# A change to a kernel

A Trainium2 kernel in Tile for eight cores. Each change is traced through the code before it is run; then its result is given, and at the end why.

## The inputs

From the reference program:

~~~python
kernel_name = 'mk_early_fusion_d1_tok_img768_r4_5a510f'
~~~

The reference program's inputs, by name, type and shape, before any split over the cores:

~~~text
x: bfloat16 [32, 3, 96, 96]
txt: bfloat16 [32, 77, 192]
L0_tok_offset_w: bfloat16 [512, 3, 16, 16]
L0_tok_offset_b: bfloat16 [512]
L0_tok_dconv_w: bfloat16 [192, 3, 16, 16]
L0_tok_bn_gamma: bfloat16 [192]
L0_tok_bn_beta: bfloat16 [192]
L0_attn_W_qkv: bfloat16 [192, 576]
L0_attn_b_qkv: bfloat16 [576]
L0_ffn_slots: bfloat16 [64, 192]
L0_ffn_scale: bfloat16 [64]
L0_ffn_fc1_weight: bfloat16 [64, 192, 768]
L0_ffn_fc1_bias: bfloat16 [64, 768]
L0_ffn_fc2_weight: bfloat16 [64, 768, 192]
L0_ffn_fc2_bias: bfloat16 [64, 192]
L0_ffn_norm_weight: bfloat16 [192]
~~~

## The kernel

This version passes the check below.

~~~python
import numpy as np
import ml_dtypes
import concourse.bass as bass
from concourse import mybir
BF = mybir.dt.bfloat16
F32 = mybir.dt.float32
I32 = mybir.dt.int32
ACT = mybir.ActivationFunctionType
ALU = mybir.AluOpType
AX = mybir.AxisListType
ENG = mybir.EngineType
GROUPS = [list(range(8))]
CORES = ("core_a", "core_b", "hbm")
NB = 4
R = 2
XP = 100
TXT = 77
IMG = 36
T = IMG + TXT
D = 192
EPS = 1e-5
LOGEXP = "natural_log_exp_and_others"
GELU = "gelu_and_others"
def input_shard_spec():
    return {
        "x": (CORES, None, None, None),
        "txt": (CORES, None, None),
        "L0_ffn_fc1_weight": (CORES, None, None),
        "L0_ffn_fc1_bias": (CORES, None),
        "L0_ffn_fc2_weight": (CORES, None, None),
        "L0_ffn_fc2_bias": (CORES, None),
    }
C_ID, C_MASK, C_SEL, C_NSEL, C_PERM = 0, 128, 128 + T, 128 + T + 96, 128 + T + 192
C_END = C_PERM + T + 1
def _constants():
    real = np.array([(i % 6) * 6 + i // 6 for i in range(IMG)] + list(range(IMG, T)))
    t, s = real[:, None], real[None, :]
    mask = np.where(s >= t, np.float32(0.99) ** np.maximum(s - t, 0).astype(np.float32), 0.0) / np.sqrt(np.float32(D))
    c = np.zeros((128, C_END), dtype=np.float32)
    c[:, :128] = np.eye(128)
    c[:T, C_MASK:C_MASK + T] = mask
    for b in range(NB):
        for ho in range(6):
            for q in range(4):
                c[b * 32 + ho * 4 + q, C_SEL + q * 24 + ho * 4 + b] = 1.0
    c[:, C_NSEL:C_NSEL + 96] = -c[:, C_SEL:C_SEL + 96]
    c[np.arange(T), C_PERM + real] = 1.0
    return c.astype(ml_dtypes.bfloat16)
def kernel(tc, ins, outs):
    nc = tc.nc
    V, S, P, G = nc.vector, nc.scalar, nc.tensor, nc.gpsimd
    out = outs[0]
    x, txt = ins["x"], ins["txt"]
    consts_d = nc.inline_tensor(_constants(), name="consts")
    with tc.tile_pool(name="sb", bufs=1) as sb, \
            tc.tile_pool(name="wk", bufs=4) as wk, \
            tc.tile_pool(name="ps", bufs=1, space=bass.MemoryType.PSUM) as ps, \
            tc.manual_schedule(engines={ENG.Activation, ENG.DVE, ENG.PE, ENG.SP, ENG.Pool}):
        def bank(n=512, dt=F32, parts=128, name="t"):
            return ps.tile([parts, n], dt, name=name, tag="t", bufs=3)
        def one(tag, n=512, parts=128):
            return ps.tile([parts, n], F32, name=tag, tag=tag)
        S.preload_act_table_set(LOGEXP)
        cst = sb.tile([128, C_END], BF, name="cst")
        nc.scalar.dma_start(out=cst[:, 0:128], in_=consts_d[:, 0:128])
        ow = sb.tile([128, 4, 768], BF, name="ow")
        for i, eng in enumerate((nc.sync, nc.scalar)):
            eng.dma_start(out=ow[:, 2 * i:2 * i + 2, :],
                          in_=ins["L0_tok_offset_w"][i * 256:(i + 1) * 256].rearrange("(q o) c h w -> o q (c h w)", q=2))
        ident = cst[:, 0:128]
        mask = cst[:T, C_MASK:C_MASK + T]
        sel = cst[:, C_SEL:C_SEL + 96]
        nsel = cst[:, C_NSEL:C_NSEL + 96]
        perm = cst[:T, C_PERM:C_PERM + T + 1]
        st = sb.tile([128, 3, 768], BF, name="st")
        V.memset(st[:, 0:2], 0.0)
        G.memset(st[:, 2:3], 0.0)
        for b in range(NB):
            eng = (nc.sync, G)[b % 2]
            p0 = b * 32
            xb = x[b].rearrange("c h w -> c (h w)")
            src = bass.AP(tensor=xb.tensor, offset=xb[0:1, 2 * 96:2 * 96 + 1].offset, ap=[[384, 22], [9216, 3], [1, 768]])
            eng.dma_start(out=st[p0 + 1:p0 + 23], in_=src)
        xe = x.rearrange("b c h w -> b c (h w)")
        nc.sync.dma_start(out=st[0:128:32, :, 192:768], in_=xe[:, :, 0:576])
        G.dma_start(out=st[23:128:32, :, 0:576], in_=xe[:, :, 90 * 96:96 * 96])
        zt = sb.tile([128, 512], BF, name="zt")
        V.memset(zt[:], 0.0)
        owT = sb.tile([97, 8, 512], BF, name="owT")
        nc.sync.dma_start(out=cst[:, 128:], in_=consts_d[:, 128:])
        nc.sync.dma_start(out=owT[96:97, 0, :], in_=ins["L0_tok_offset_b"].rearrange("(a n) -> a n", a=1))
        dw = sb.tile([96, 2, 768], BF, name="dw")
        nc.sync.dma_start(out=dw[:], in_=ins["L0_tok_dconv_w"].rearrange("(h o) c y x -> o h (c y x)", h=2))
        txs = sb.tile([TXT, NB, D], BF, name="txs")
        G.dma_start(out=txs[:], in_=txt.rearrange("b t d -> t b d"))
        slots = sb.tile([64, D], BF, name="slots")
        G.dma_start(out=slots[:], in_=ins["L0_ffn_slots"][:, :])
        sscale = sb.tile([64, 1], BF, name="sscale")
        G.dma_start(out=sscale[:], in_=ins["L0_ffn_scale"].rearrange("(s a) -> s a", a=1))
        wq = sb.tile([97, 2, 576], BF, name="wq")
        nc.sync.dma_start(out=wq[:96], in_=ins["L0_attn_W_qkv"].rearrange("(h p) n -> p h n", h=2))
        nc.sync.dma_start(out=wq[96:97, 0, :], in_=ins["L0_attn_b_qkv"].rearrange("(a n) -> a n", a=1))
        htok = sb.tile([T, NB, D], BF, name="htok")
        nc.sync.dma_start(out=htok[IMG:T], in_=txt.rearrange("b t d -> t b d"))
        gb = sb.tile([96, 2, 2], BF, name="gb")
        nc.sync.dma_start(out=gb[:, 0, :], in_=ins["L0_tok_bn_gamma"].rearrange("(h p) -> p h", h=2))
        nc.sync.dma_start(out=gb[:, 1, :], in_=ins["L0_tok_bn_beta"].rearrange("(h p) -> p h", h=2))
        nw = sb.tile([T, D], BF, name="nw")
        nc.sync.dma_start(out=nw[:], in_=ins["L0_ffn_norm_weight"].rearrange("(a n) -> a n", a=1).to_broadcast([T, D]))
        b2 = sb.tile([8, D], BF, name="b2")
        nc.sync.dma_start(out=b2[:], in_=ins["L0_ffn_fc2_bias"][:, :])
        w1 = sb.tile([97, 8, 2, 768], BF, name="w1")
        w2 = sb.tile([128, 8, 6, D], BF, name="w2")
        nc.sync.dma_start(out=w1[96:97, :, 0, :], in_=ins["L0_ffn_fc1_bias"].rearrange("(a s) n -> a s n", a=1))
        for s in range(8):
            nc.sync.dma_start(out=w1[:96, s], in_=ins["L0_ffn_fc1_weight"][s].rearrange("(h p) o -> p h o", h=2))
        for s in range(8):
            nc.sync.dma_start(out=w2[:, s], in_=ins["L0_ffn_fc2_weight"][s].rearrange("(p j) o -> p j o", j=6))
        epsv = sb.tile([128, 8], F32, name="epsv")
        eps_at = {}
        def const(val):
            if val not in eps_at:
                eps_at[val] = len(eps_at)
                V.memset(epsv[:, eps_at[val]:eps_at[val] + 1], val)
            return eps_at[val]
        SQ = float(np.sqrt(192.0))
        for val in (0.0, -1.0, EPS, EPS * EPS / (1 + EPS), D * EPS, float(np.log(SQ))):
            const(val)
        def rsqrt(dst, src, eps, np_, gain=1.0):
            i, g = const(eps), const(0.0 if gain == 1.0 else float(np.log(gain)))
            S.activation(dst, src, ACT.Ln, bias=epsv[:np_, i:i + 1])
            S.activation(dst, dst, ACT.Exp, scale=-0.5, bias=epsv[:np_, g:g + 1])
        def keep_warm(n, cols=512, tag="sacc0"):
            w = one(tag)
            for _ in range(n):
                P.matmul(w[:, 0:cols], zt[:, 0:128], zt[:, 0:cols], start=True, stop=True, skip_group_check=True)
        ones = sb.tile([T, 128], BF, name="ones")
        V.memset(ones[:], 1.0)
        onef = sb.tile([128, 1], F32, name="onef")
        V.memset(onef[:], 1.0)
        XD = sb.tile([128, 8, 3, XP], BF, name="XD")
        YD = sb.tile([128, 7, 3, XP], BF, name="YD")
        XY = sb.tile([128, 7, 3, XP], BF, name="XY")
        for t_ in (XD, YD):
            f = t_[:].rearrange("p r c w -> p (r c) w")
            V.memset(f[:, :, 0:R], 0.0)
            V.memset(f[:, :, R + 95:XP], 0.0)
        xT = sb.tile([97, 6, 2, 4, 24], BF, name="xT")
        G.memset(xT[96:97, :, 0, 0, :], 1.0)
        ofz = sb.tile([128, 4, 6, 128], BF, name="ofz")
        G.memset(ofz[:], 0.0)
        dwr = sb.tile([96, 2, 768], BF, name="dwr")
        for h in range(2):
            G.tensor_copy(dwr[:, h].rearrange("o (y c x) -> o y c x", c=3, y=16),
                          dw[:, h].rearrange("o (c y x) -> o y c x", c=3, y=16))
        xh = sb.tile([97, 2, NB, T], BF, name="xh")
        G.memset(xh[96:97, 0], 1.0)
        yr = sb.tile([97, 8, 2, 8, NB], BF, name="yr")
        G.memset(yr[96:97, :, 0], 1.0)
        wT = sb.tile([96, 8, D], BF, name="wT")
        qT = sb.tile([96, 2, NB, T], BF, name="qT")
        kT = sb.tile([96, 2, NB, T], BF, name="kT")
        s1 = sb.tile([TXT, 2, NB], F32, name="s1")
        v1 = sb.tile([TXT, NB], F32, name="v1")
        g1 = sb.tile([TXT, NB], F32, name="g1")
        n1 = sb.tile([TXT, NB], F32, name="n1")
        junk = sb.tile([T, D], BF, name="junk")
        xt1 = sb.tile([TXT, NB, D], BF, name="xt1")
        ssq = sb.tile([64, 1], F32, name="ssq")
        sj = sb.tile([64, D], BF, name="sj")
        sl = sb.tile([64, D], BF, name="sl")
        slT = sb.tile([96, 2, 64], BF, name="slT")
        b2a = sb.tile([128, 8], BF, name="b2a")
        b2b = sb.tile([64, 8], BF, name="b2b")
        nws = sb.tile([T, D], BF, name="nws")
        def conv_weights(k4):
            pt = bank(1024, BF)
            for k in range(4):
                for h in range(2):
                    P.transpose(pt[:96, k * 192 + h * 96:k * 192 + h * 96 + 96],
                                dwr[:, h, (k4 * 4 + k) * 96:(k4 * 4 + k + 1) * 96], ident[:96, :96])
            S.copy(wT[:, k4 * 4:k4 * 4 + 4].rearrange("p k o -> p (k o)"), pt[:96, :768])
        def text_stats(b):
            S.activation(junk[:TXT], txs[:, b], ACT.Square, accum_out=s1[:, 1, b:b + 1])
            S.activation(junk[:TXT], txs[:, b], ACT.Copy, accum_out=s1[:, 0, b:b + 1])
        def text_var():
            V.tensor_scalar(n1[:], s1[:, 0], -1.0 / D, None, op0=ALU.mult)
            V.tensor_mul(v1[:], n1[:], n1[:])
            V.scalar_tensor_tensor(v1[:], s1[:, 1], 1.0 / D, v1[:], op0=ALU.mult, op1=ALU.subtract)
            V.tensor_scalar(ssq[:], ssq[:], 1e-10, None, op0=ALU.max)
        def text_rstd():
            rsqrt(g1[:], v1[:], EPS, TXT)
            rsqrt(ssq[:], ssq[:], 0.0, 64)
        def text_bias():
            V.tensor_mul(n1[:], n1[:], g1[:])
            V.tensor_mul(ssq[:], ssq[:], sscale[:])
        def text_norm():
            for b in range(NB):
                S.activation(xt1[:, b], txs[:, b], ACT.Identity, scale=g1[:, b:b + 1], bias=n1[:, b:b + 1])
            S.activation(sl[:], slots[:], ACT.Copy, scale=ssq[:])
            S.mul(nws[:], nw[:], float((1.0 + EPS) ** -0.5))
        def text_transpose():
            pt = bank(1024, BF)
            for h in range(2):
                for b in range(NB):
                    o0 = (h * NB + b) * 78
                    P.transpose(pt[:96, o0:o0 + TXT], xt1[:, b, h * 96:(h + 1) * 96], ident[:TXT, :TXT])
            S.copy(xh[:96, :, :, IMG:T], pt[:96, 0:8 * 78].rearrange("p (h b t) -> p h b t", h=2, b=NB)[:, :, :, 0:TXT])
            pt = bank(1024, BF)
            for h in range(2):
                P.transpose(pt[:96, h * 64:h * 64 + 64], sl[:, h * 96:(h + 1) * 96], ident[:64, :64])
            P.transpose(pt[:, 128:136], b2[:, 0:128], ident[:8, :8])
            P.transpose(pt[:64, 136:144], b2[:, 128:192], ident[:8, :8])
            S.copy(slT[:].rearrange("p h s -> p (h s)"), pt[:96, 0:128])
            S.copy(b2a[:], pt[:, 128:136])
            S.copy(b2b[:], pt[:64, 136:144])
        def text_qk(which):
            dst = (qT, kT)[which]
            for h in range(2):
                pq = bank(NB * TXT, parts=96)
                for c in range(2):
                    kk = 97 - c
                    o0 = which * D + h * 96
                    P.matmul(pq[:], wq[:kk, c, o0:o0 + 96], xh[:kk, c, :, IMG:T], start=c == 0, stop=c == 1)
                S.copy(dst[:, h, :, IMG:T], pq[:].rearrange("p (b t) -> p b t", b=NB))
        keep_warm(5)
        owr = sb.tile([128, 4, 768], BF, name="owr")
        for o in range(4):
            V.tensor_copy(owr[:, o].rearrange("o (y c x) -> o y c x", c=3, y=16),
                          ow[:, o].rearrange("o (c y x) -> o y c x", c=3, y=16))
        owp = []
        for o in range(4):
            owp.append(bank(1024, BF) if o < 3 else ps.tile([128, 1024], BF, name="owp3", tag="off0"))
            for k in range(8):
                P.transpose(owp[o][:96, k * 128:(k + 1) * 128], owr[:, o, k * 96:(k + 1) * 96], ident)
        def offset_weights(o):
            (V.tensor_copy if o % 2 else S.copy)(owT[:96, :, o * 128:(o + 1) * 128],
                                                 owp[o][:96, :].rearrange("p (k o) -> p k o", k=8))
        for o in range(3):
            offset_weights(o)
        def spread(t4):
            return t4[:].rearrange("p w h (y c x) -> p (h y) c w x", y=2, c=3)
        def win(t, r0, c0):
            return t[:, r0:r0 + 4, :, c0:c0 + 96].rearrange("p y c (w x) -> p y c w x", w=6)
        sacc = [one("sacc%d" % i) for i in range(3)]
        def accumulate(pr, first, last, m):
            for wo in range(6):
                for kh in range(2):
                    slot = (wo % 2) * 2 + kh
                    P.matmul(sacc[wo // 2][:96, slot * 96:slot * 96 + 96], pr[:, wo, kh, :], m,
                             start=first and slot == 0, stop=last, skip_group_check=True)
        pr0 = sb.tile([128, 6, 2, 96], BF, name="pr0")
        str_ = st[:].rearrange("p c (r w x) -> p r c w x", r=8, w=6)
        stv = st[:].rearrange("p c (r w) -> p c r w", r=8)
        for k in range(4):
            V.tensor_copy(spread(pr0)[:, k], str_[:, R + k])
        keep_warm(4, tag="off1")
        accumulate(pr0, True, False, sel)
        keep_warm(3, tag="off1")
        offset_weights(3)
        text_stats(0)
        text_stats(1)
        for i in (1, 0, 2):
            (V.tensor_copy if i == 1 else S.copy)(
                xT[:96, 2 * i:2 * i + 2].rearrange("p a b c d -> p (a b c d)"), sacc[i][:96, 0:384])
        V.tensor_sub(YD[:, :, :, R:R + 96].rearrange("p r c w -> p c r w"), stv[:, :, 1:8], stv[:, :, 0:7])
        V.tensor_sub(XD[:, :, :, R:R + 95].rearrange("p r c w -> p c r w"), stv[:, :, :, 1:96], stv[:, :, :, 0:95])
        V.tensor_copy(XD[:, :, :, R - 1:R].rearrange("p r c w -> p c r w"), stv[:, :, :, 0:1])
        V.tensor_scalar(XD[:, :, :, R + 95:R + 96].rearrange("p r c w -> p c r w"), stv[:, :, :, 95:96], -1.0, None, op0=ALU.mult)
        V.tensor_sub(XY[:, :, :, 0:XP - 1], XD[:, 1:8, :, 0:XP - 1], XD[:, 0:7, :, 0:XP - 1])
        offp = [one("off0"), one("off1")]
        d = sb.tile([128, 2, 384], BF, name="d")
        def offsets_out(qo):
            for wo in range(6):
                P.matmul(offp[wo // 4][:, (wo % 4) * 128:(wo % 4 + 1) * 128], ofz[:, qo, wo, :], ident,
                         start=qo == 0 and wo % 4 == 0, stop=qo == 3, skip_group_check=True)
        for qo in range(4):
            pt = bank(144)
            k = 0
            for q in range(4):
                for kh in range(2):
                    kk = 97 if k == 0 else 96
                    P.matmul(pt[:], owT[:kk, k, qo * 128:(qo + 1) * 128], xT[:kk, :, kh, q, :],
                             start=k == 0, stop=k == 7)
                    k += 1
            if qo:
                offsets_out(qo - 1)
            S.copy(ofz[:, qo].rearrange("p w (b h q) -> p w h b q", b=4, h=8)[:, :, 0:6, :, qo],
                   pt[:].rearrange("p (w h b) -> p w h b", w=6, h=6))
        offsets_out(3)
        dv = d[:].rearrange("p y (k w j) -> p y k w j", k=4, w=6)
        for yx in range(2):
            S.copy(dv[:, yx, :, 0:4], offp[0][:, 0:512].rearrange("p (w k j y) -> p y k w j", w=4, k=4, j=16)[:, yx])
            V.tensor_copy(dv[:, yx, :, 4:6], offp[1][:, 0:256].rearrange("p (w k j y) -> p y k w j", w=2, k=4, j=16)[:, yx])
        rp = sb.tile([128, 4, 2, 384], BF, name="rp")
        V.tensor_scalar(rp[:, 0], d[:], 0.0, 1.0, op0=ALU.max, op1=ALU.min)
        V.tensor_scalar(rp[:, 1], d[:], 0.0, -1.0, op0=ALU.min, op1=ALU.max)
        m1 = const(-1.0)
        S.activation(rp[:, 2], d[:], ACT.Relu, bias=epsv[:, m1:m1 + 1])
        S.activation(rp[:, 3], d[:], ACT.Relu, scale=-1.0, bias=epsv[:, m1:m1 + 1])
        far = sb.tile([128, 2], F32, name="far")
        both = sb.tile([128, 2, 384], BF, name="both")
        bjunk = sb.tile([128, 2, 384], BF, name="bjunk")
        bprod = sb.tile([128, 384], BF, name="bprod")
        def far_flags():
            V.tensor_add(both[:], rp[:, 2], rp[:, 3])
            S.activation(bjunk[:], both[:], ACT.Relu, bias=epsv[:, m1:m1 + 1], accum_out=far[:, 1:2])
        def far_both():
            V.tensor_mul(bprod[:], both[:, 0], both[:, 1])
            S.activation(bjunk[:, 0], bprod[:], ACT.Copy, accum_out=far[:, 0:1])
        fs = sb.tile([1, 2], F32, name="fs")
        fi = sb.tile([1, 1], I32, name="fi")
        def far_level():
            pt = bank(2, parts=1)
            P.matmul(pt[:], onef[:], far[:], start=True, stop=True)
            V.tensor_scalar(fs[:], pt[:], 0.0, None, op0=ALU.is_gt)
            V.scalar_tensor_tensor(fi[:], fs[:, 1:2], 2.0, fs[:, 0:1], op0=ALU.mult, op1=ALU.add)
        def text_rest():
            text_stats(2)
            text_stats(3)
            S.activation(sj[:], slots[:], ACT.Square, accum_out=ssq[:])
        gaps = {0: text_rest, 2: lambda: conv_weights(0), 4: lambda: conv_weights(1), 6: far_flags, 7: far_both,
                8: text_var, 9: text_rstd, 12: far_level, 13: lambda: (text_bias(), text_norm())}
        shift = [0, -1, 1, -2]
        wgt = sb.tile([128, 4, 4, 384], BF, name="wgt")
        def cross(i, j):
            return win(XY, R + shift[i], R + shift[j]), wgt[:, i, j, :], (i == 3) != (j == 3)
        def weights(i, j0, j1):
            V.tensor_mul(wgt[:, i, j0:j1], rp[:, j0:j1, 1, :], rp[:, i, 0, :].unsqueeze(1).to_broadcast([128, j1 - j0, 384]))
        def product(eng, term, name):
            img, w, neg = term
            pr = wk.tile([128, 6, 2, 96], BF, name=name, bufs=2 if eng is G else 4)
            wb = w.rearrange("p (k w x) -> p k w x", k=4, w=6).unsqueeze(2).to_broadcast([128, 4, 3, 6, 16])
            eng.tensor_mul(spread(pr), img, wb)
            return pr, nsel if neg else sel
        xs_ = [(win(XD, R, R + shift[j]), rp[:, j, 1, :], j == 3) for j in range(4)]
        ys_ = [(win(YD, R + shift[j], R), rp[:, j, 0, :], j == 3) for j in range(4)]
        on_pool = [ys_[1], ys_[2], ys_[3], cross(1, 2), cross(2, 1)]
        on_vec = [xs_[0], xs_[1], ys_[0], (0, 0, 4), cross(0, 0), cross(0, 1), xs_[2], xs_[3], cross(0, 2), cross(0, 3),
                  (1, 0, 4), (2, 0, 2), cross(1, 0), cross(1, 1), cross(1, 3), (3, 0, 2), cross(2, 0), cross(3, 0), cross(3, 1)]
        tv, tp, n = 0.0, 0.0, 0
        pooled = []
        def feed_pool(count):
            nonlocal tp
            for _ in range(count):
                tp += 2.45
                pooled.append((tp, product(G, on_pool.pop(0), "prp")))
        def drain_pool(now):
            while pooled and pooled[0][0] <= now:
                pr, m = pooled.pop(0)[1]
                accumulate(pr, False, False, m)
        feed_pool(2)
        for item in on_vec:
            if len(item) == 3 and isinstance(item[0], int):
                weights(*item)
                tv += 0.9
                continue
            tv += 0.68
            pr, m = product(V, item, "pr")
            drain_pool(tv)
            accumulate(pr, False, False, m)
            if on_pool and len(pooled) < 2 and (len(on_pool) == 3 or n >= 10):
                feed_pool(1)
            if n in gaps:
                gaps[n]()
            n += 1
        assert not on_pool
        drain_pool(1e9)
        level = nc.values_load(fi[0:1, 0:1], min_val=0, max_val=3)
        with tc.If(level > 0):
            for i in (2, 3):
                weights(i, 2, 4)
            for i in (2, 3):
                for j in (2, 3):
                    pr, m = product(V, cross(i, j), "pr")
                    accumulate(pr, False, i == 3 and j == 3, m)
        sT = sb.tile([96, 6, 2, 4, 24], BF, name="sT")
        for i in range(3):
            (V.tensor_copy if i == 1 else S.copy)(
                sT[:, 2 * i:2 * i + 2].rearrange("p a b c d -> p (a b c d)"), sacc[i][:96, 0:384])
        yp = bank(288, parts=96)
        for h in range(2):
            for k in range(8):
                P.matmul(yp[:, h * 144:(h + 1) * 144], wT[:, k, h * 96:(h + 1) * 96],
                         sT[:, :, k % 2, k // 2, :], start=k == 0, stop=k == 7)
        bst = sb.tile([96, 12], F32, name="bst")
        bsr = sb.tile([96, 8, 12], F32, name="bsr")
        for h in range(2):
            V.bn_stats(bst[:, h * 6:(h + 1) * 6], yp[:, h * 144:(h + 1) * 144])
        text_transpose()
        for which in range(2):
            text_qk(which)
        keep_warm(6, tag="sacc0")
        with tc.collective(replica_groups=GROUPS, shared_outs=[bsr[:]], sems=1) as cc:
            inc = cc.remote_dma_broadcast_einops(bsr[:], bst[:], remote_sem=cc.sems[0], repeat="R p f -> S p R f")
            cc.wait_inc(cc.sems[0], inc, acquire=[bsr[:]])
        mv = sb.tile([96, 2, 2], F32, name="mv")
        for h in range(2):
            V.bn_aggr(mv[:, h], bsr[:, :, h * 6:(h + 1) * 6])
        bsc = sb.tile([96, 2], F32, name="bsc")
        bbi = sb.tile([96, 2], F32, name="bbi")
        rsqrt(bsc[:], mv[:, :, 1], EPS, 96)
        S.preload_act_table_set(GELU)
        V.tensor_mul(bsc[:], bsc[:], gb[:, 0, :])
        V.tensor_mul(bbi[:], mv[:, :, 0], bsc[:])
        V.tensor_sub(bbi[:], gb[:, 1, :], bbi[:])
        hT = sb.tile([96, 2, NB, IMG], BF, name="hT")
        for h in range(2):
            S.activation(hT[:, h].rearrange("p b i -> p i b"), yp[:, h * 144:(h + 1) * 144].rearrange("p (i b) -> p i b", b=NB),
                         ACT.Gelu, bias=bbi[:, h:h + 1], scale=bsc[:, h:h + 1])
        S.preload_act_table_set(LOGEXP)
        NI = NB * IMG
        sm = bank(NI, parts=96)
        for h in range(2):
            P.matmul(sm[:], ones[:96, :96], hT[:, h], start=h == 0, stop=h == 1)
        keep_warm(3, tag="sacc1")
        xc = sb.tile([96, 2, NI], BF, name="xc")
        sq = sb.tile([96, 2, NI], BF, name="sq")
        for h in range(2):
            V.scalar_tensor_tensor(xc[:, h], sm[:], -1.0 / D, hT[:, h].rearrange("p b t -> p (b t)"), op0=ALU.mult, op1=ALU.add)
        V.tensor_mul(sq[:], xc[:], xc[:])
        vr = bank(NI, parts=96)
        for h in range(2):
            P.matmul(vr[:], ones[:96, :96], sq[:, h], start=h == 0, stop=h == 1)
        pt = bank(1024, BF)
        for b in range(NB):
            for h in range(2):
                P.transpose(pt[:IMG, b * D + h * 96:b * D + h * 96 + 96], hT[:, h, b, :], ident[:96, :96])
        keep_warm(2, tag="sacc1")
        rs = sb.tile([96, NI], F32, name="rs")
        rsqrt(rs[:], vr[:], D * EPS, 96, SQ)
        S.copy(htok[0:IMG].rearrange("p b d -> p (b d)"), pt[:IMG, 0:NB * D])
        for h in range(2):
            V.tensor_mul(xh[:96, h, :, 0:IMG], xc[:, h].rearrange("p (b t) -> p b t", b=NB),
                         rs[:].rearrange("p (b t) -> p b t", b=NB))
        for which, dst in ((0, qT), (1, kT)):
            pq = bank(2 * NI, parts=96)
            for h in range(2):
                for c in range(2):
                    kk = 97 - c
                    o0 = which * D + h * 96
                    P.matmul(pq[:, h * NI:(h + 1) * NI], wq[:kk, c, o0:o0 + 96], xh[:kk, c, :, 0:IMG], start=c == 0, stop=c == 1)
            (S.copy if which else V.tensor_copy)(dst[:, :, :, 0:IMG], pq[:].rearrange("p (h b t) -> p h b t", h=2, b=NB))
        pairs = ((0, 1), (2, 3))
        v = sb.tile([T, NB, D], BF, name="v")
        pp = sb.tile([T, NB, T], BF, name="pp")
        for pr2, bs in enumerate(pairs):
            pv = one("sacc%d" % (1 + pr2), 384, T)
            for i, b in enumerate(bs):
                for c in range(2):
                    kk = 97 - c
                    P.matmul(pv[:, i * D:(i + 1) * D], xh[:kk, c, b, :], wq[:kk, c, 384:576], start=c == 0, stop=c == 1)
            scp = bank(2 * T, parts=T)
            for i, b in enumerate(bs):
                for c in range(2):
                    P.matmul(scp[:, i * T:(i + 1) * T], kT[:, c, b, :], qT[:, c, b, :], start=c == 0, stop=c == 1)
            S.copy(v[:, bs[0]:bs[0] + 2].rearrange("p b d -> p (b d)"), pv[:])
            V.tensor_mul(pp[:, bs[0]:bs[0] + 2], scp[:].rearrange("p (b s) -> p b s", b=2),
                         mask.unsqueeze(1).to_broadcast([T, 2, T]))
        h2p = [one("off0", parts=T), one("off1", parts=T)]
        for pr2, bs in enumerate(pairs):
            for i, b in enumerate(bs):
                o = h2p[pr2][:, i * D:(i + 1) * D]
                P.matmul(o, ident[:T, :T], htok[:, b, :], start=True, stop=False)
                P.matmul(o, pp[:, b, :], v[:, b, :], start=False, stop=True)
        keep_warm(8, tag="sacc1")
        h2 = sb.tile([T, NB, D], BF, name="h2")
        st2 = sb.tile([T, NB, 6], F32, name="st2")
        mv2 = sb.tile([T, NB, 2], F32, name="mv2")
        g2 = sb.tile([T, NB], F32, name="g2")
        xn = sb.tile([T, NB, D], BF, name="xn")
        tok = sb.tile([T, NB, D], BF, name="tok")
        nrm = sb.tile([T, NB], F32, name="nrm")
        tokT = sb.tile([96, 2, NB, T], BF, name="tokT")
        def hp(b):
            return h2p[b // 2][:, (b % 2) * D:(b % 2 + 1) * D]
        for bs in pairs:
            for b in bs:
                V.bn_stats(st2[:, b], hp(b))
                V.bn_aggr(mv2[:, b], st2[:, b])
            rsqrt(g2[:, bs[0]:bs[0] + 2], mv2[:, bs[0]:bs[0] + 2, 1], EPS * EPS / (1 + EPS), T)
        for bs in pairs:
            for b in bs:
                V.tensor_scalar(xn[:, b], hp(b), mv2[:, b, 0:1], g2[:, b:b + 1], op0=ALU.subtract, op1=ALU.mult)
                V.tensor_mul(xn[:, b], xn[:, b], nws[:])
                S.activation(junk[:], xn[:, b], ACT.Square, accum_out=nrm[:, b:b + 1])
        lst = [bank(2 * T, parts=64) for _ in range(2)]
        lts = [one("sacc0", 256, T), one("sacc2", 256, T)]
        dm = sb.tile([64, NB], F32, name="dm")
        dg = sb.tile([64, NB, 64], BF, name="dg")
        for pr2, bs in enumerate(pairs):
            bb = slice(bs[0], bs[0] + 2)
            V.tensor_scalar(nrm[:, bb], nrm[:, bb], 1e-10, None, op0=ALU.max)
            rsqrt(nrm[:, bb], nrm[:, bb], 0.0, T)
            pt = bank(1024, BF)
            for i, b in enumerate(bs):
                V.tensor_scalar(tok[:, b], xn[:, b], nrm[:, b:b + 1], None, op0=ALU.mult)
                for h in range(2):
                    o0 = (h * 2 + i) * 114
                    P.transpose(pt[:96, o0:o0 + T], tok[:, b, h * 96:(h + 1) * 96], ident[:T, :T])
            S.copy(tokT[:, :, bb, :], pt[:96, 0:4 * 114].rearrange("p (h b t) -> p h b t", h=2, b=2)[:, :, :, 0:T])
            for c in range(2):
                P.matmul(lst[pr2][:], slT[:, c, :], tokT[:, c, bb, :], start=c == 0, stop=c == 1)
            for b in bs:
                for c in range(2):
                    P.matmul(lts[0][:, b * 64:(b + 1) * 64], tokT[:, c, b, :], slT[:, c, :], start=b == 0 and c == 0, stop=False,
                             skip_group_check=True)
            V.tensor_reduce(dm[:, bb], lst[pr2][:].rearrange("p (b t) -> p b t", b=2), axis=AX.X, op=ALU.max, negate=True)
            V.tensor_mul(dg[:, bb], ident[:64, :64].unsqueeze(1).to_broadcast([64, 2, 64]),
                         dm[:, bb].unsqueeze(2).to_broadcast([64, 2, 64]))
            for b in bs:
                P.matmul(lts[0][:, b * 64:(b + 1) * 64], ones[:64, :T], dg[:, b, :], start=False, stop=b == NB - 1,
                         skip_group_check=True)
            for b in bs:
                for c in range(2):
                    P.matmul(lts[1][:, b * 64:(b + 1) * 64], tokT[:, c, b, :], slT[:, c, :], start=c == 0, stop=c == 1)
        de = sb.tile([T, NB, 64], BF, name="de")
        S.activation(de[:].rearrange("p b s -> p (b s)"), lts[0][:], ACT.Exp)
        dsp = bank(256, parts=96)
        P.matmul(dsp[:], ones[:T, :96], de[:].rearrange("p b s -> p (b s)"), start=True, stop=True)
        yps = bank(512, parts=96)
        for h in range(2):
            for b in range(NB):
                o0 = (h * NB + b) * 64
                P.matmul(yps[:, o0:o0 + 64], xn[:, b, h * 96:(h + 1) * 96], de[:, b, :], start=True, stop=True)
        dsr = sb.tile([96, 256], F32, name="dsr")
        S.activation(dsr[:], dsp[:], ACT.Ln)
        S.activation(dsr[:], dsr[:], ACT.Exp, scale=-1.0)
        ys = sb.tile([96, 8, 2, 8, NB], BF, name="ys")
        for h in range(2):
            V.tensor_mul(ys[:, :, h].rearrange("p S s b -> p b S s"),
                         yps[:, h * 256:(h + 1) * 256].rearrange("p (b S s) -> p b S s", b=NB, S=8),
                         dsr[:].rearrange("p (b S s) -> p b S s", b=NB, S=8))
        with tc.collective(replica_groups=GROUPS, shared_outs=[yr[:]], sems=1) as cc:
            inc = cc.remote_dma_broadcast_einops(
                yr[:96].rearrange("p R h s b -> p R (h s b)"), ys[:].rearrange("p S h s b -> p S (h s b)"),
                remote_sem=cc.sems[0], rearrange="R p S f -> S p R f")
            cc.wait_inc(cc.sems[0], inc, acquire=[yr[:]])
        cm = sb.tile([T, NB], F32, name="cm")
        V.tensor_reduce(cm[:], lts[1][:].rearrange("p (b s) -> p b s", b=NB), axis=AX.X, op=ALU.max, negate=True)
        ce = sb.tile([T, NB, 64], BF, name="ce")
        cs = sb.tile([T, NB], F32, name="cs")
        cn = sb.tile([T, NB, 64], BF, name="cn")
        for b in range(NB):
            S.activation(ce[:, b], lts[1][:, b * 64:(b + 1) * 64], ACT.Exp, bias=cm[:, b:b + 1], accum_out=cs[:, b:b + 1])
        S.preload_act_table_set(GELU)
        V.reciprocal(cs[:], cs[:])
        V.tensor_mul(cn[:], ce[:], cs[:].unsqueeze(2).to_broadcast([T, NB, 64]))
        T1 = T + 1
        cT = sb.tile([64, NB, T1], BF, name="cT")
        pt = bank(512, parts=64)
        for b in range(NB):
            P.matmul(pt[:, b * T1:(b + 1) * T1], cn[:, b], perm, start=True, stop=True)
        V.tensor_copy(cT[:].rearrange("p b t -> p (b t)"), pt[:, 0:NB * T1])
        for i in range(2):
            V.tensor_copy(h2[:, 2 * i:2 * i + 2].rearrange("p b d -> p (b d)"), h2p[i][:, 0:384])
        keep_warm(4, tag="sacc1")
        hg = sb.tile([128, 8, 6, 32], BF, name="hg")
        for sp in range(4):
            f1 = one(("sacc0", "sacc1", "sacc2", "off0")[sp])
            for si in range(2):
                s = 2 * sp + si
                for j in range(6):
                    o0 = si * 192 + j * 32
                    for c in range(2):
                        kk = 97 - c
                        P.matmul(f1[:, o0:o0 + 32], w1[:kk, s, c].rearrange("p (m j) -> p j m", j=6)[:, j, :],
                                 yr[:kk, :, c, s, :], start=c == 0, stop=c == 1)
            S.activation(hg[:, 2 * sp:2 * sp + 2].rearrange("p s j b -> p (s j b)"), f1[:, 0:384], ACT.Gelu)
        cuts = ((0, 128), (128, 64))
        y2s = [sb.tile([n, 8, 8, NB], BF, name="y2s%d" % i) for i, (_, n) in enumerate(cuts)]
        y2r = [sb.tile([n, 8, 8, NB], BF, name="y2r%d" % i) for i, (_, n) in enumerate(cuts)]
        y2c = sb.tile([64, NB, D], BF, name="y2c")
        with tc.collective(replica_groups=GROUPS, shared_outs=[y2r[0][:], y2r[1][:]], sems=2) as cc:
            for i, (d0, n) in enumerate(cuts):
                y2p = bank(256, parts=n)
                for s in range(8):
                    for j in range(6):
                        P.matmul(y2p[:, s * 32:(s + 1) * 32], w2[:, s, j, d0:d0 + n], hg[:, s, j, :],
                                 start=j == 0, stop=j == 5)
                V.tensor_add(y2s[i][:].rearrange("p S s b -> p s S b"),
                             y2p[:].rearrange("p (s S b) -> p s S b", s=8, S=8),
                             (b2a, b2b)[i][:].unsqueeze(2).unsqueeze(3).to_broadcast([n, 8, 8, NB]))
                inc = cc.remote_dma_broadcast_einops(
                    y2r[i][:].rearrange("p R s b -> p R (s b)"), y2s[i][:].rearrange("p S s b -> p S (s b)"),
                    remote_sem=cc.sems[i], rearrange="R p S f -> S p R f")
            U = T1 // 2
            fos = [one(t_, parts=U) for t_ in ("sacc0", "sacc1", "sacc2", "off0")]
            for b in range(NB):
                for k in range(2):
                    P.matmul(fos[b][:, k * D:(k + 1) * D], perm[:, k:T1:2], h2[:, b, :], start=k == 0, stop=False,
                             skip_group_check=True)
            for i in range(2):
                cc.wait_inc(cc.sems[i], inc, acquire=[y2r[i][:]])
        for i, (d0, n) in enumerate(cuts):
            pt = bank(512, BF, parts=64)
            for b in range(NB):
                P.transpose(pt[:, b * n:(b + 1) * n], y2r[i][:, :, :, b].rearrange("p R s -> p (R s)"), ident[:n, :n])
            (S.copy if i else V.tensor_copy)(y2c[:, :, d0:d0 + n], pt[:, 0:NB * n].rearrange("p (b d) -> p b d", b=NB))
        ot = sb.tile([U, NB, 2, D], BF, name="ot")
        og = sb.tile([U, 2, 8, 2, 2 * D], BF, name="og")
        ov = out.rearrange("(r b) t d -> b t r d", r=8)
        with tc.collective(replica_groups=GROUPS, shared_outs=[og[:]], sems=2) as cc:
            for b in range(NB):
                fo = fos[b]
                for k in range(2):
                    P.matmul(fo[:, k * D:(k + 1) * D], cT[:, b, k:T1:2], y2c[:, b], start=False, stop=k == 1,
                             skip_group_check=True)
                (V.tensor_copy if b % 2 else S.copy)(ot[:, b].rearrange("p k d -> p (k d)"), fo[:, 0:2 * D])
                if b % 2:
                    inc = cc.remote_dma_broadcast_einops(og[:, b // 2].rearrange("p r b f -> p r (b f)"),
                                                         ot[:, b - 1:b + 1].rearrange("p b k d -> p (b k d)"),
                                                         remote_sem=cc.sems[b // 2], repeat="R p f -> S p R f")
            for i in range(2):
                cc.wait_inc(cc.sems[i], inc, acquire=[og[:, i]])
        for b in range(NB):
            src = bass.AP(tensor=out[:, :, :].tensor, offset=b * T * D,
                          ap=[[2 * D, U - 1], [NB * T * D, 8], [1, 2 * D]])
            (nc.sync, nc.scalar)[b % 2].dma_start(out=src, in_=og[0:U - 1, b // 2, :, b % 2, :])
        for i in range(2):
            (nc.sync, nc.scalar)[i].dma_start(
                out=out.rearrange("(r b) t d -> t r b d", r=8)[T - 1:T, :, 2 * i:2 * i + 2, :],
                in_=og[U - 1:U, i, :, :, 0:D])
~~~

## The check

Each version is built for the chip and then run in the instruction-level simulator with its race detector on. The run must end, and the outputs must be finite and agree with the reference within bounds. A version can fail by a data race, a semaphore race, a deadlock, NaN or inf, wrong values, a read of memory that it has not written, or a refusal by the build. The simulator fills memory that was never written with NaN and refuses most reads of bytes that still belong to an earlier tile. Tile gives a tile its slot at its first write; tiles of one tag take their slots in the order in which the code first writes them, while other ready work may be reordered; a deadlock over slots is found when the kernel is built. The race detector takes semaphore waits and drains, with what follows from them, as order. Queue order serves between TensorE's matmuls and transposes, except in the row-tile case below; on another engine it does not order a compute instruction's write after an earlier compute instruction's read, whatever the distance. It also counts as data races, when nothing orders them, two engines on one PSUM bank and 32-partition quadrant, reads included; two matmuls from different row tiles of one tiling mode into one bank and quadrant; and two Pool instructions in which different Q7 cores both read or both write the same 16 partitions, the cores being counted from each operand's start partition. A wait on an engine's compute instruction covers its earlier compute instructions. Most reads of SBUF or PSUM bytes last written under another tensor's name are refused, padding included.

## Change 1, to the kernel above

~~~diff
--- before.py
+++ after.py
@@ -258,11 +258,10 @@
         accumulate(pr0, True, False, sel)
         keep_warm(3, tag="off1")
         offset_weights(3)
-        text_stats(0)
-        text_stats(1)
         for i in (1, 0, 2):
             (V.tensor_copy if i == 1 else S.copy)(
                 xT[:96, 2 * i:2 * i + 2].rearrange("p a b c d -> p (a b c d)"), sacc[i][:96, 0:384])
+        text_stats(0)
         V.tensor_sub(YD[:, :, :, R:R + 96].rearrange("p r c w -> p c r w"), stv[:, :, 1:8], stv[:, :, 0:7])
         V.tensor_sub(XD[:, :, :, R:R + 95].rearrange("p r c w -> p c r w"), stv[:, :, :, 1:96], stv[:, :, :, 0:95])
         V.tensor_copy(XD[:, :, :, R - 1:R].rearrange("p r c w -> p c r w"), stv[:, :, :, 0:1])
@@ -310,17 +309,19 @@
             S.activation(bjunk[:, 0], bprod[:], ACT.Copy, accum_out=far[:, 0:1])
         fs = sb.tile([1, 2], F32, name="fs")
         fi = sb.tile([1, 1], I32, name="fi")
+        def far_sum():
+            farp.append(bank(2, parts=1))
+            P.matmul(farp[0][:], onef[:], far[:], start=True, stop=True)
         def far_level():
-            pt = bank(2, parts=1)
-            P.matmul(pt[:], onef[:], far[:], start=True, stop=True)
-            V.tensor_scalar(fs[:], pt[:], 0.0, None, op0=ALU.is_gt)
+            V.tensor_scalar(fs[:], farp[0][:], 0.0, None, op0=ALU.is_gt)
             V.scalar_tensor_tensor(fi[:], fs[:, 1:2], 2.0, fs[:, 0:1], op0=ALU.mult, op1=ALU.add)
+        farp = []
         def text_rest():
-            text_stats(2)
-            text_stats(3)
+            for b in (1, 2, 3):
+                text_stats(b)
             S.activation(sj[:], slots[:], ACT.Square, accum_out=ssq[:])
         gaps = {0: text_rest, 2: lambda: conv_weights(0), 4: lambda: conv_weights(1), 6: far_flags, 7: far_both,
-                8: text_var, 9: text_rstd, 12: far_level, 13: lambda: (text_bias(), text_norm())}
+                8: text_var, 9: text_rstd, 10: far_sum, 13: far_level, 12: lambda: (text_bias(), text_norm())}
         shift = [0, -1, 1, -2]
         wgt = sb.tile([128, 4, 4, 384], BF, name="wgt")
         def cross(i, j):
@@ -336,8 +337,8 @@
         xs_ = [(win(XD, R, R + shift[j]), rp[:, j, 1, :], j == 3) for j in range(4)]
         ys_ = [(win(YD, R + shift[j], R), rp[:, j, 0, :], j == 3) for j in range(4)]
         on_pool = [ys_[1], ys_[2], ys_[3], cross(1, 2), cross(2, 1)]
-        on_vec = [xs_[0], xs_[1], ys_[0], (0, 0, 4), cross(0, 0), cross(0, 1), xs_[2], xs_[3], cross(0, 2), cross(0, 3),
-                  (1, 0, 4), (2, 0, 2), cross(1, 0), cross(1, 1), cross(1, 3), (3, 0, 2), cross(2, 0), cross(3, 0), cross(3, 1)]
+        on_vec = [xs_[0], xs_[1], ys_[0], (0, 0, 4), cross(0, 0), cross(0, 1), (1, 0, 4), xs_[2], xs_[3], cross(0, 2), cross(0, 3),
+                  (2, 0, 2), cross(1, 0), cross(1, 1), cross(1, 3), (3, 0, 2), cross(2, 0), cross(3, 0), cross(3, 1)]
         tv, tp, n = 0.0, 0.0, 0
         pooled = []
         def feed_pool(count):
@@ -359,7 +360,7 @@
             pr, m = product(V, item, "pr")
             drain_pool(tv)
             accumulate(pr, False, False, m)
-            if on_pool and len(pooled) < 2 and (len(on_pool) == 3 or n >= 10):
+            if on_pool and len(pooled) < 2 and (len(on_pool) == 3 or n >= 5):
                 feed_pool(1)
             if n in gaps:
                 gaps[n]()
~~~

### Trace

1. Inventory of the diff, in its order.
   - Hunk 1: `text_stats(0)` moves after the three `xT` copies, and `text_stats(1)` leaves this place. Buffers: `junk`, `txs`, `s1`.
   - Hunk 2: `far_level` is split. `far_sum` takes a PSUM bank of tag "t" and does the matmul; `far_level` reads `farp[0]`. `farp` is a new Python list. `text_rest` now does batches 1, 2, 3. The `gaps` table becomes 10: `far_sum`, 12: bias and norm, 13: `far_level`.
   - Hunk 3: in `on_vec`, `(1, 0, 4)` moves to just after `cross(0, 1)`; `(2, 0, 2)` stays after `cross(0, 3)`. Buffer: `wgt`.
   - Hunk 4: the feed threshold falls from `n >= 10` to `n >= 5`. It alters when Pool products from `on_pool` are issued.

2. Hunk 1: is every column of `s1` written before its reader? `text_stats(0)` writes `s1[:, 1, 0:1]` and `s1[:, 0, 0:1]`; `text_rest` at gap 0 writes columns 1, 2, 3. The reader is `text_var` at gap 8, which reads `s1[:, 0]` and `s1[:, 1]` whole. All eight columns precede it in program order. `ssq` is still written by the Square in `text_rest`, before the `max` in `text_var`. `junk[:TXT]` is a scratch output on ScalarE only at this point. The moved activations read only `txs`, loaded by an early DMA, so Tile's dependency tracking covers them.

3. Hunk 2, names: `far_sum` appends to `farp`, which is bound by `farp = []` after the `def` but before any gap runs. `far_sum` is called once, at n = 10, and `far_level` at n = 13, so `farp[0]` exists. Are 10 through 13 reached? The products in `on_vec` are xs0, xs1, ys0, c00, c01, xs2, xs3, c02, c03, c10, c11, c13, c20, c30, c31: fifteen, so n runs 0 to 14.

4. Hunk 2, data: `far[:, 1:2]` is written by `far_flags` at 6 and `far[:, 0:1]` by `far_both` at 7; the matmul at 10 reads both columns afterwards. The result bank is held from gap 10 to gap 13. Tag "t" has three slots, and the banks taken inside the loop are `conv_weights` at 2 and 4 and this one. Gap 12 runs `text_bias` and `text_norm`, which take no bank. The next tag "t" user is `yp`, after `far_level`. No cycle over slots arises. `fi` is written before `nc.values_load(fi[0:1, 0:1], ...)`.

5. Hunk 2, the swap: `text_bias` at 12 reads `n1`, `g1`, `ssq`. `text_var` at 8 and `text_rstd` at 9 wrote them. `text_norm` at 12 writes `xt1`, `sl`, `nws`, whose readers, such as `text_transpose`, come after the loop. This closes.

6. Hunks 3 and 4 must be run together, because the Pool queue holds two products that read `wgt`: `cross(1, 2)` reads `wgt[:, 1, 2, :]` and `cross(2, 1)` reads `wgt[:, 2, 1, :]`. The writers are `weights(1, 0, 4)` and `weights(2, 0, 2)`. Does each writer come earlier in program order than its Pool reader?
   - Before the loop: `feed_pool(2)` issues ys1 (2.45) and ys2 (4.90). `on_pool` holds ys3, c12, c21.
   - n = 0, xs0: tv 0.68. n = 1, xs1: 1.36. n = 2, ys0: 2.04. Nothing drains; `pooled` has length 2, so nothing is fed.
   - `weights(0, 0, 4)`: tv 2.94. n = 3, c00: tv 3.62, 2.45 drains, `len(on_pool) == 3`, so ys3 is fed with tp 7.35.
   - n = 4, c01: tv 4.30; 4.90 stays.
   - `weights(1, 0, 4)`: tv 5.20.
   - n = 5, xs2: tv 5.88; 4.90 drains, `pooled` is 1, and n >= 5 holds, so `cross(1, 2)` is fed with tp 9.80. `wgt[:, 1, 0:4]` was written one item earlier.

7. Continuing to the last Pool entry.
   - n = 6, xs3: tv 6.56; `pooled` is [7.35, 9.80], nothing fed.
   - n = 7, c02: tv 8 × 0.68 + 1.8 = 7.24; 7.35 stays.
   - n = 8, c03: tv 7.92; 7.35 drains, `pooled` is 1, `on_pool` is [c21], and n >= 5 holds. `feed_pool(1)` issues `product(G, cross(2, 1), "prp")` here.
   - Only the next item of `on_vec` is `(2, 0, 2)`, which runs `V.tensor_mul(wgt[:, i, j0:j1], ...)` with i = 2.
   So the Pool multiply that reads `wgt[:, 2, 1, :]` is traced before the instruction that writes it. The margin of 7.92 over 7.35 is far above any rounding.

8. Can anything else have filled those bytes? `wgt` is `sb.tile([128, 4, 4, 384], BF, name="wgt")`, allocated once in a pool with `bufs=1` and its own tag. Before n = 8 only `weights(0, 0, 4)` and `weights(1, 0, 4)` write it: rows 0 and 1. No memset covers it. Could Tile put the write first? It follows dependencies in the traced order, so the later write is a write-after-read against the Pool instruction and is held behind it. The engines are also under `manual_schedule`. The read therefore always precedes the write, which makes it an ordered read of unwritten bytes, not a race.

9. With the old threshold, n >= 10 would have come after `(2, 0, 2)`, which precedes c10 at n = 9; the lowered threshold is what removed that cover. Downstream, the `pr` made from those bytes would be NaN and enter all three `sacc` banks through `accumulate`, spreading to every image column.

10. Weighing: hunks 1 and 2 close on writer-before-reader lines. `cross(1, 2)` closes on the moved `(1, 0, 4)`. `cross(2, 1)` does not close: at n = 8 it reads `wgt[:, 2, 1, :]`, 384 bf16 per partition, never written, on every schedule. NaN in the accumulators would be its consequence, met later than the read itself. The forecast is a failure by a read of memory that was never written.

Verdict before the run: it reads memory that it has not written, or goes out of bounds (chance of passing: 3 in 100).

### Result

The version read memory that it had not written, or went out of bounds.

~~~text
concourse.bass_interp.WorkerFailure: Worker process crashed during simulation: 1 (exit code 1), 2 (exit code 1), 3 (exit code 1), 4 (exit code 1), 5 (exit code 1), 6 (exit code 1), 7 (exit code 1), 8 (exit code 1)
Worker 1 raised RuntimeError: Attempt to read data for sbuf tensor wgt_381 (id: 59) accessed memory that's uninitialized
(The other workers' errors are in this exception's `raised`, and on stderr.)
~~~

## Trying a fix

Steps 7 and 8 found this fault: the message's `wgt_381` is `wgt`, whose `wgt[:, 2, 1, :]` the Pool product `cross(2, 1)`, fed at n = 8, reads before `(2, 0, 2)`. A repair can put that write before n = 8's feed; moving it keeps the early feed.

~~~diff
--- before.py
+++ after.py
@@ -338,6 +338,6 @@
         ys_ = [(win(YD, R + shift[j], R), rp[:, j, 0, :], j == 3) for j in range(4)]
         on_pool = [ys_[1], ys_[2], ys_[3], cross(1, 2), cross(2, 1)]
-        on_vec = [xs_[0], xs_[1], ys_[0], (0, 0, 4), cross(0, 0), cross(0, 1), (1, 0, 4), xs_[2], xs_[3], cross(0, 2), cross(0, 3),
-                  (2, 0, 2), cross(1, 0), cross(1, 1), cross(1, 3), (3, 0, 2), cross(2, 0), cross(3, 0), cross(3, 1)]
+        on_vec = [xs_[0], xs_[1], ys_[0], (0, 0, 4), cross(0, 0), cross(0, 1), (1, 0, 4), xs_[2], xs_[3], cross(0, 2), (2, 0, 2),
+                  cross(0, 3), cross(1, 0), cross(1, 1), cross(1, 3), (3, 0, 2), cross(2, 0), cross(3, 0), cross(3, 1)]
         tv, tp, n = 0.0, 0.0, 0
         pooled = []
~~~

After `cross(0, 2)` at 7.24, `(2, 0, 2)` brings `tv` to 8.14 and `cross(0, 3)` to 8.82. Only then does 7.35 drain and `cross(2, 1)` get fed with `tp` 12.25, its weights written. It drains at n = 12, where `tv` is 12.44. Each third "prp" tile follows the drain that frees its slot, and all fifteen products remain. The remaining risk is a fault elsewhere in the change that the failed read hid. Chance of passing: 93 in 100.

The patched version passed the check.

The run bears out the forecast: the patch cures the fault, since `(2, 0, 2)` now comes before `cross(0, 3)` and `cross(2, 1)` is still fed at n = 8. It keeps all four hunks and gives up only the place of `cross(0, 3)`, now behind that multiply on VectorE. Moving the write was not the only repair: by the code, a feed held until after `(2, 0, 2)` would also read written weights, at the cost of the early feed. The feed test still counts products without looking at rows. No hunk was tested alone, nor was the patched version run on a chip.

## Why change 1 failed

The deciding rule comes from the code: `product(G, ...)` must be issued after the `weights(...)` call that fills the slice of `wgt` it reads.

Before the change, `n >= 10` held both such Pool products until after their writers, which stood ahead of `cross(1, 0)`.

By the code, a chip's Pool multiply would use whatever those SBUF bytes held, and `accumulate` would add the product into all three `sacc` banks.

The trace in hindsight. The forecast was right. Steps 6 and 7 decided it: the hand-run times 3.62, 5.88, 7.24 and 7.92 recount correctly. Step 8 rightly ruled out another writer and a reordering, and step 9's account of the old threshold holds. The result shows that the read was refused in `wgt` itself, before any NaN could reach the outputs. Steps 2 to 5 agree with the patched version, which keeps hunks 1 and 2 and passes, though neither hunk was run alone.

To carry over. When a change moves a condition that decides at build time when queued work is issued, or a call that writes what that work reads, replay the loop with its real counters and check that each issued product comes after the call that writes the slice it reads.
